# Semaphores for the two-part loads of the residual stream X and the layer-norm statistics that wait on them

A Trainium2 kernel in raw Bass, reviewed for correctness before it was run.

## The reference

~~~python
import numpy as np
import jax
import jax.numpy as jnp
def _softmax(x, axis=-1):
    return jax.nn.softmax(x, axis=axis)
def _gelu(x):
    return jax.nn.gelu(x, approximate=True)
def _silu(x):
    return jax.nn.silu(x)
def _sigmoid(x):
    return jax.nn.sigmoid(x)
def _layernorm(x, axis=-1, eps=1e-05):
    m = jnp.mean(x, axis=axis, keepdims=True)
    v = jnp.var(x, axis=axis, keepdims=True)
    return (x - m) / jnp.sqrt(v + eps)
def _scatter_add(tgt, idx, src, axis=0):
    return tgt.at[idx].add(src)
def _segment_sum(src, seg, n):
    return jax.ops.segment_sum(src, seg, n)
kernel_name = 'mk_hybrid_d1_jaxref_r4_ed8cb4'
def setup_inputs(seed: int=0):
    np.random.seed(seed)
    _w = jnp.asarray
    def _L0_attn_a_setup():
        import jax, jax.numpy as jnp
        import numpy as np
        from jax import lax
        D_MODEL = 256
        EXPAND = 2
        D_INNER = EXPAND * D_MODEL
        HEADDIM = 64
        NHEADS = D_INNER // HEADDIM
        D_STATE = 128
        D_CONV = 4
        NGROUPS = 1
        CONV_DIM = D_INNER + 2 * NGROUPS * D_STATE
        D_IN_PROJ = 2 * D_INNER + 2 * NGROUPS * D_STATE + NHEADS
        BATCH, SEQLEN = (2, 512)
        EPS = 1e-05
        def _causal_depthwise_conv(x, w, b):
            K = w.shape[1]
            xp = jnp.pad(x, ((0, 0), (K - 1, 0), (0, 0)))
            L = x.shape[1]
            out = b[None, None, :]
            for k in range(K):
                out = out + xp[:, k:k + L, :] * w[:, k][None, None, :]
            return out
        def _ssd_scan(dt, A, x, Bm, Cm):
            Bsz = x.shape[0]
            dA = jnp.exp(dt * A[None, None, :])
            dtx = dt[..., None] * x
            def step(h, inp):
                dA_t, dtx_t, B_t, C_t = inp
                h = h * dA_t[:, :, None, None] + dtx_t[..., None] * B_t[:, None, None, :]
                y = jnp.einsum('bhpn,bn->bhp', h, C_t)
                return (h, y)
            h0 = jnp.zeros((Bsz, NHEADS, HEADDIM, D_STATE), x.dtype)
            _, ys = lax.scan(step, h0, (dA.transpose(1, 0, 2), dtx.transpose(1, 0, 2, 3), Bm.transpose(1, 0, 2), Cm.transpose(1, 0, 2)))
            return ys.transpose(1, 0, 2, 3)
        key = jax.random.key(seed)
        ks = jax.random.split(key, 10)
        u = jax.random.normal(ks[0], (BATCH, SEQLEN, D_MODEL), jnp.float32)
        W_in = jax.random.normal(ks[1], (D_IN_PROJ, D_MODEL), jnp.float32) * D_MODEL ** (-0.5)
        conv_w = jax.random.normal(ks[2], (CONV_DIM, D_CONV), jnp.float32) * D_CONV ** (-0.5)
        conv_b = jnp.zeros((CONV_DIM,), jnp.float32)
        dt_bias = jnp.log(jnp.exp(jax.random.uniform(ks[3], (NHEADS,), jnp.float32, minval=0.001, maxval=0.1)) - 1.0)
        A_log = jnp.log(jax.random.uniform(ks[4], (NHEADS,), jnp.float32, minval=1.0, maxval=16.0))
        D = jnp.ones((NHEADS,), jnp.float32)
        norm_w = jnp.ones((D_INNER,), jnp.float32)
        W_out = jax.random.normal(ks[5], (D_MODEL, D_INNER), jnp.float32) * D_INNER ** (-0.5)
        return {'u': u, 'W_in': W_in, 'conv_w': conv_w, 'conv_b': conv_b, 'dt_bias': dt_bias, 'A_log': A_log, 'D': D, 'norm_w': norm_w, 'W_out': W_out}
    _L0_attn_a_in = _L0_attn_a_setup()
    def _L0_attn_b_setup():
        import jax, jax.numpy as jnp
        import numpy as np
        NUM_HEAD = 16
        HEAD_DIM = 64
        RES_DIM = 256
        LN_EPS = 1e-05
        def _layer_norm(x, w, b):
            mu = jnp.mean(x, axis=-1, keepdims=True)
            var = jnp.var(x, axis=-1, keepdims=True)
            return (x - mu) * jax.lax.rsqrt(var + LN_EPS) * w + b
        key = jax.random.key(seed)
        k1, k2, k3 = jax.random.split(key, 3)
        slen, bsz = (512, 4)
        x = jax.random.normal(k1, (slen, bsz, RES_DIM), dtype=jnp.float32)
        w_qkv = jax.random.normal(k2, (NUM_HEAD * 3 * HEAD_DIM, RES_DIM), dtype=jnp.float32) * (1.0 / np.sqrt(RES_DIM))
        w_out = jax.random.normal(k3, (RES_DIM, NUM_HEAD * HEAD_DIM), dtype=jnp.float32) * (1.0 / np.sqrt(NUM_HEAD * HEAD_DIM))
        ln_w = jnp.ones((RES_DIM,), dtype=jnp.float32)
        ln_b = jnp.zeros((RES_DIM,), dtype=jnp.float32)
        return {'x': x, 'w_qkv': w_qkv, 'w_out': w_out, 'ln_w': ln_w, 'ln_b': ln_b}
    _L0_attn_b_in = _L0_attn_b_setup()
    def _L0_ffn_setup():
        import jax, jax.numpy as jnp
        import numpy as np
        D, H, N, K = (256, 512, 8, 2)
        B, S = (4, 512)
        key = jax.random.key(seed)
        ks = jax.random.split(key, 4)
        x = jax.random.normal(ks[0], (B, S, D), dtype=jnp.float32)
        Wr = jax.random.normal(ks[1], (N, D), dtype=jnp.float32) / np.sqrt(D)
        br = jnp.zeros((N,), jnp.float32)
        Wl1 = jax.random.normal(ks[2], (N, D, 2 * H), dtype=jnp.float32) / np.sqrt(D)
        bl1 = jnp.zeros((N, 2 * H), jnp.float32)
        Wl2 = jax.random.normal(ks[3], (N, H, D), dtype=jnp.float32) / np.sqrt(H)
        bl2 = jnp.zeros((N, D), jnp.float32)
        biases_N = jnp.zeros((N,), jnp.float32)
        return {'x': x, 'Wr': Wr, 'br': br, 'Wl1': Wl1, 'bl1': bl1, 'Wl2': Wl2, 'bl2': bl2, 'biases_N': biases_N}
    _L0_ffn_in = _L0_ffn_setup()
    _d = {'L0_attn_a_u': _L0_attn_a_in['u'], 'L0_attn_a_W_in': _L0_attn_a_in['W_in'], 'L0_attn_a_conv_w': _L0_attn_a_in['conv_w'], 'L0_attn_a_conv_b': _L0_attn_a_in['conv_b'], 'L0_attn_a_dt_bias': _L0_attn_a_in['dt_bias'], 'L0_attn_a_A_log': _L0_attn_a_in['A_log'], 'L0_attn_a_D': _L0_attn_a_in['D'], 'L0_attn_a_norm_w': _L0_attn_a_in['norm_w'], 'L0_attn_a_W_out': _L0_attn_a_in['W_out'], 'L0_attn_b_w_qkv': _L0_attn_b_in['w_qkv'], 'L0_attn_b_w_out': _L0_attn_b_in['w_out'], 'L0_attn_b_ln_w': _L0_attn_b_in['ln_w'], 'L0_attn_b_ln_b': _L0_attn_b_in['ln_b'], 'L0_ffn_Wr': _L0_ffn_in['Wr'], 'L0_ffn_br': _L0_ffn_in['br'], 'L0_ffn_Wl1': _L0_ffn_in['Wl1'], 'L0_ffn_bl1': _L0_ffn_in['bl1'], 'L0_ffn_Wl2': _L0_ffn_in['Wl2'], 'L0_ffn_bl2': _L0_ffn_in['bl2'], 'L0_ffn_biases_N': _L0_ffn_in['biases_N']}
    _x0 = _d['L0_attn_a_u']
    _d['L0_attn_a_u'] = jax.random.normal(jax.random.fold_in(jax.random.key(seed), 1), (2, 2048, 256), dtype=_x0.dtype)
    del _x0
    return _d
def reference(L0_attn_a_u, L0_attn_a_W_in, L0_attn_a_conv_w, L0_attn_a_conv_b, L0_attn_a_dt_bias, L0_attn_a_A_log, L0_attn_a_D, L0_attn_a_norm_w, L0_attn_a_W_out, L0_attn_b_w_qkv, L0_attn_b_w_out, L0_attn_b_ln_w, L0_attn_b_ln_b, L0_ffn_Wr, L0_ffn_br, L0_ffn_Wl1, L0_ffn_bl1, L0_ffn_Wl2, L0_ffn_bl2, L0_ffn_biases_N):
    def _L0_attn_a_ref(u, W_in, conv_w, conv_b, dt_bias, A_log, D, norm_w, W_out):
        import jax, jax.numpy as jnp
        import numpy as np
        from jax import lax
        D_MODEL = 256
        EXPAND = 2
        D_INNER = EXPAND * D_MODEL
        HEADDIM = 64
        NHEADS = D_INNER // HEADDIM
        D_STATE = 128
        D_CONV = 4
        NGROUPS = 1
        CONV_DIM = D_INNER + 2 * NGROUPS * D_STATE
        D_IN_PROJ = 2 * D_INNER + 2 * NGROUPS * D_STATE + NHEADS
        BATCH, SEQLEN = (2, 512)
        EPS = 1e-05
        def _causal_depthwise_conv(x, w, b):
            K = w.shape[1]
            xp = jnp.pad(x, ((0, 0), (K - 1, 0), (0, 0)))
            L = x.shape[1]
            out = b[None, None, :]
            for k in range(K):
                out = out + xp[:, k:k + L, :] * w[:, k][None, None, :]
            return out
        def _ssd_scan(dt, A, x, Bm, Cm):
            Bsz = x.shape[0]
            dA = jnp.exp(dt * A[None, None, :])
            dtx = dt[..., None] * x
            def step(h, inp):
                dA_t, dtx_t, B_t, C_t = inp
                h = h * dA_t[:, :, None, None] + dtx_t[..., None] * B_t[:, None, None, :]
                y = jnp.einsum('bhpn,bn->bhp', h, C_t)
                return (h, y)
            h0 = jnp.zeros((Bsz, NHEADS, HEADDIM, D_STATE), x.dtype)
            _, ys = lax.scan(step, h0, (dA.transpose(1, 0, 2), dtx.transpose(1, 0, 2, 3), Bm.transpose(1, 0, 2), Cm.transpose(1, 0, 2)))
            return ys.transpose(1, 0, 2, 3)
        Bsz, L, _ = u.shape
        zxbcdt = jnp.einsum('bld,ed->ble', u, W_in)
        z = zxbcdt[..., :D_INNER]
        xBC = zxbcdt[..., D_INNER:D_INNER + CONV_DIM]
        dt = zxbcdt[..., D_INNER + CONV_DIM:]
        xBC = jax.nn.silu(_causal_depthwise_conv(xBC, conv_w, conv_b))
        x = xBC[..., :D_INNER].reshape(Bsz, L, NHEADS, HEADDIM)
        Bm = xBC[..., D_INNER:D_INNER + D_STATE]
        Cm = xBC[..., D_INNER + D_STATE:]
        dt = jax.nn.softplus(dt + dt_bias[None, None, :])
        A = -jnp.exp(A_log)
        y = _ssd_scan(dt, A, x, Bm, Cm)
        y = y + D[None, None, :, None] * x
        y = y.reshape(Bsz, L, D_INNER)
        y = y * jax.nn.silu(z)
        y = y * lax.rsqrt(jnp.mean(y * y, axis=-1, keepdims=True) + EPS) * norm_w[None, None, :]
        return jnp.einsum('ble,de->bld', y, W_out)
    def _L0_attn_b_ref(x, w_qkv, w_out, ln_w, ln_b):
        import jax, jax.numpy as jnp
        import numpy as np
        NUM_HEAD = 16
        HEAD_DIM = 64
        RES_DIM = 256
        LN_EPS = 1e-05
        def _layer_norm(x, w, b):
            mu = jnp.mean(x, axis=-1, keepdims=True)
            var = jnp.var(x, axis=-1, keepdims=True)
            return (x - mu) * jax.lax.rsqrt(var + LN_EPS) * w + b
        slen, bsz, _ = x.shape
        scale = 1.0 / np.sqrt(RES_DIM).astype(np.float32)
        x_in = _layer_norm(x, ln_w, ln_b)
        qkv = x_in @ w_qkv.T
        qkv = qkv.reshape(slen, bsz, NUM_HEAD, 3 * HEAD_DIM)
        q, k, v = jnp.split(qkv, 3, axis=-1)
        scores = jnp.einsum('ibnd,jbnd->ijbn', q, k) * scale
        attn = jax.nn.softmax(scores, axis=1)
        attn_out = jnp.einsum('ijbn,jbnd->ibnd', attn, v)
        attn_out = attn_out.reshape(slen, bsz, NUM_HEAD * HEAD_DIM)
        attn_out = attn_out @ w_out.T
        return x + attn_out
    def _L0_ffn_ref(x, Wr, br, Wl1, bl1, Wl2, bl2, biases_N):
        import jax, jax.numpy as jnp
        import numpy as np
        D, H, N, K = (256, 512, 8, 2)
        B, S = (4, 512)
        Bb, Ss, Dd = x.shape
        scores_BSN = jnp.einsum('bsd,nd->bsn', x, Wr) + br
        w_BSN = jax.nn.softmax(scores_BSN, axis=-1)
        _, idx_BSK = jax.lax.top_k(scores_BSN + biases_N[None, None, :], K)
        val_BSK = jnp.take_along_axis(w_BSN, idx_BSK, axis=-1)
        val_BSK = val_BSK / jnp.sum(val_BSK, axis=-1, keepdims=True)
        M = Bb * Ss
        x_MD = x.reshape(M, Dd)
        idx_MK = idx_BSK.reshape(M, K)
        val_MK = val_BSK.reshape(M, K)
        h_NM2H = jnp.einsum('md,ndh->nmh', x_MD, Wl1) + bl1[:, None, :]
        a_NMH, b_NMH = (h_NM2H[..., :H], h_NM2H[..., H:])
        y_NMD = jnp.einsum('nmh,nhd->nmd', jax.nn.silu(a_NMH) * b_NMH, Wl2) + bl2[:, None, :]
        ew_MN = jnp.zeros((M, N), x.dtype)
        ew_MN = ew_MN.at[jnp.arange(M)[:, None], idx_MK].set(val_MK)
        y_MD = jnp.einsum('mn,nmd->md', ew_MN, y_NMD)
        return y_MD.reshape(Bb, Ss, Dd)
    x = L0_attn_a_u
    x = x + _L0_attn_a_ref(_layernorm(x, axis=-1), L0_attn_a_W_in, L0_attn_a_conv_w, L0_attn_a_conv_b, L0_attn_a_dt_bias, L0_attn_a_A_log, L0_attn_a_D, L0_attn_a_norm_w, L0_attn_a_W_out)
    x = x + _L0_ffn_ref(_layernorm(x, axis=-1), L0_ffn_Wr, L0_ffn_br, L0_ffn_Wl1, L0_ffn_bl1, L0_ffn_Wl2, L0_ffn_bl2, L0_ffn_biases_N)
    x = x + _L0_attn_b_ref(_layernorm(x, axis=-1), L0_attn_b_w_qkv, L0_attn_b_w_out, L0_attn_b_ln_w, L0_attn_b_ln_b)
    x = x + _L0_ffn_ref(_layernorm(x, axis=-1), L0_ffn_Wr, L0_ffn_br, L0_ffn_Wl1, L0_ffn_bl1, L0_ffn_Wl2, L0_ffn_bl2, L0_ffn_biases_N)
    return x
_drawn_inputs = setup_inputs
def setup_inputs(seed=0):
    import zlib
    import numpy as np
    out = dict(_drawn_inputs(seed))
    spreads = {'L0_attn_a_conv_b': (0.0, 0.1),
     'L0_attn_a_D': (1.0, 0.2),
     'L0_attn_a_norm_w': (1.0, 0.2),
     'L0_attn_b_ln_w': (1.0, 0.2),
     'L0_attn_b_ln_b': (0.0, 0.1),
     'L0_ffn_br': (0.0, 0.1),
     'L0_ffn_bl1': (0.0, 0.1),
     'L0_ffn_bl2': (0.0, 0.1),
     'L0_ffn_biases_N': (0.0, 0.1)}
    factors = {}
    for name, (base, spread) in spreads.items():
        noise = np.random.default_rng([zlib.crc32(name.encode()), seed]).standard_normal(out[name].shape)
        drawn = base * np.exp(spread * noise) if base else spread * noise
        out[name] = jnp.asarray(drawn.astype(out[name].dtype))
    for name, factor in factors.items():
        out[name] = (out[name] * factor).astype(out[name].dtype)
    return out
~~~

## The kernel before

This version failed with a semaphore race:

~~~text
SemaphoreRace: DVE (I-238) waits for semaphore $105 loaded_x >= 16, which can be met by SP (I-52) (incremented it to 16) and also by SP (I-53) (incremented it to 32): on hardware the wait may pass after either.
~~~

Parts that the change does not touch are left out, as marked.

~~~python
import concourse.bass as bass
from concourse import mybir
from contextlib import ExitStack
B, L, D = 2, 2048, 256
P = 128
NC = L // P
NQ = B * NC
KD = D // P
H, HD = 8, 64
DI = H * HD
NS = 128
CONV = DI + 2 * NS
MC = CONV // P
TAPS = 4
E, HF = 8, 512
TOPK = 2
KF = HF // P
SLOTS_T = B * L * TOPK // P + E - 1
ST = SLOTS_T + 1
AH, AD = 16, 64
AI = AH * AD
KA = AI // P
EPS = 1e-5
NTOK = B * L
BIG = 3.0e38
MASKED = -1.0e30
C_ID, C_UP, C_ONE, C_US, C_IOTA, C_MASK = 0, 128, 256, 384, 512, 640
C_IT = 768
C_TOK = C_IT + ST
C_K128 = C_TOK + NQ
C_REV = C_K128 + NQ
C_PAD = C_REV + E
C_N = C_PAD + 1
def hybrid_block(nc: bass.Bass, u, w_in, conv_w, conv_b, dt_bias, a_log, d_skip, norm_w, w_mix_out,
                 w_qkv, w_att_out, ln_w, ln_b, w_route, b_route, w1, b1, w2, b2, bias_n, consts, out):
    f32, bf16, i32 = mybir.dt.float32, mybir.dt.bfloat16, mybir.dt.int32
    ALU = mybir.AluOpType
    ACT = mybir.ActivationFunctionType
    AX = mybir.AxisListType
    ds = bass.ds
    ctx = ExitStack()
    with ctx:
        def sb(name, cols, dt=f32):
            return ctx.enter_context(nc.sbuf_tensor(name, [P, cols], dt))
        def sem(name):
            return ctx.enter_context(nc.semaphore(name))
        X = sb("X", NQ * D)
        KEEP = sb("KEEP", NQ * D)
        W1 = sb("W1", E * KD * 2 * HF)
        W1v = W1[:, :].rearrange("p (e k n) -> p e k n", e=E, k=KD)
        CST = sb("CST", C_N)
        WR = sb("WR", KD * E)
        STATS = sb("STATS", NQ * 6)
        MEAN, RSTD, VARE, RST2 = (sb(n, NQ) for n in ("MEAN", "RSTD", "VARE", "RST2"))
        TMP = [sb(f"TMP{i}", NQ) for i in range(3)]
        ROUTE_B = sb("ROUTE_B", 2 * E)
        GATE = sb("GATE", ST)
        IDX = sb("IDX", ST, i32)
        EXPERT = sb("EXPERT", ST, i32)
        IDC = sb("IDC", 4, i32)
        PHASE = sb("PHASE", 18848)
        Xv = X[:, :].rearrange("p (q d) -> p q d", d=D)
        KEEPv = KEEP[:, :].rearrange("p (q d) -> p q d", d=D)
        STv = STATS[:, :].rearrange("p (q s) -> p q s", s=6)
        ident = CST[:, C_ID:C_ID + P]
        def carve(base):
            at = [0]
            def take(cols):
                at[0] += cols
                assert at[0] <= base.shape[1], at[0]
                return base[:, at[0] - cols:at[0]]
            return take
        BK = [ctx.enter_context(nc.psum_tensor(f"BK{i}", [P, 512], f32)) for i in range(8)]
        def spread(ap, n):
            return ap.unsqueeze(2).broadcast_to([ap.shape[0], ap.shape[1], n])
        def repeat(ap, n):
            return ap.unsqueeze(1).broadcast_to([ap.shape[0], n, ap.shape[1]])
        def need(eng, s, value):
            if not isinstance(value, int) or value > 0:
                eng.wait_ge(s, value)
        class Steps:
            def __init__(self, eng, s):
                self.eng, self.s, self.n = eng, s, 0
            def __call__(self, instruction):
                instruction.then_inc(self.s, 1)
                self.n += 1
                return self.n
            def after(self, n=None):
                self.eng.wait_ge(self.s, self.n if n is None else n)
            def clear(self):
                if self.n:
                    self.after()
                    self.eng.sem_clear(self.s)
                    self.n = 0
        bar = sem("phase_done")
        bars = {}
        def barrier(eng, gp=False):
            n = bars[id(eng)] = bars.get(id(eng), 0) + 1
            eng.drain().then_inc(bar, 1)
            eng.wait_ge(bar, 5 * n)
        dve_step, act_step, pool_step, pe_step = sem("dve_step"), sem("act_step"), sem("pool_step"), sem("pe_step")
        loaded_x, loaded_small, loaded_w1, loaded_w2 = sem("loaded_x"), sem("loaded_small"), sem("loaded_w1"), sem("loaded_w2")
        stored_x, zeroed = sem("stored_x"), sem("zeroed")
        xn_dram = nc.dram_tensor("xn_dram", [NTOK + P, D], f32, kind="Internal").ap()
        acc_dram = nc.dram_tensor("acc_dram", [NTOK + P, D], f32, kind="Internal").ap()
        take = carve(PHASE)
        WIN = take(KD * 1288).rearrange("p (k n) -> p k n", k=KD)
        WOUT = take(4 * D).rearrange("p (k n) -> p k n", k=4)
        CW = take(MC * TAPS).rearrange("p (m s) -> p m s", m=MC)
        CB = take(MC)
        DTB, ALG, DSK = take(H), take(H), take(H)
        NW = take(4)
        PA, PNC, PEC, PDT, PWD, PET = (take(NQ * H) for _ in range(6))
        XB = take(MC * 2 * 131).rearrange("p (m b t) -> p m b t", m=MC, b=2)
        ACC = take(MC * 2 * P).rearrange("p (m b t) -> p m b t", m=MC, b=2)
        XC = take(MC * 2 * P).rearrange("p (m b t) -> p m b t", m=MC, b=2)
        XTS = take(2 * D).rearrange("p (k b t) -> p k b t", k=KD, b=2)
        XS, XDT, XDEC, DX, ZS, SST = (take(2 * DI).rearrange("p (b n) -> p b n", b=2) for _ in range(6))
        BT = take(2 * NS).rearrange("p (b n) -> p b n", b=2)
        Y = take(2 * DI).rearrange("p (b n) -> p b n", b=2)
        YT = take(2 * 4 * P).rearrange("p (b k t) -> p b k t", b=2, k=4)
        LM = W1[:, (E - 1) * KD * 2 * HF:].rearrange("p (b h i) -> p b h i", b=2, h=H)
        SS = take(NQ)
        ANOW = take(2 * H).rearrange("p (b h) -> p b h", b=2)
        MB = CST[:, C_MASK:C_MASK + P].bitcast(bf16)
        identb, maskb = MB[:, 0:P], MB[:, P:2 * P]
        SP_ = [ACC.rearrange("p m b t -> p (m b t)")[:, i * 256:(i + 1) * 256] for i in range(6)]
        XNB0 = W1[:, (E - 1) * KD * 2 * HF:].rearrange("p (s n) -> p s n", s=4)
        XT0 = XDT
        take = carve(PHASE)
        W2 = take(E * KF * D).rearrange("p (e k n) -> p e k n", e=E, k=KF)
        B1 = take(E * 2 * HF).rearrange("p (e n) -> p e n", e=E)
        B2 = take(E * D).rearrange("p (e n) -> p e n", e=E)
        ftake = carve(KEEP)
        XG, YO = (ftake(2 * D).rearrange("p (b n) -> p b n", b=2) for _ in range(2))
        XTF = ftake(2 * D).rearrange("p (b k t) -> p b k t", b=2, k=KD)
        HA, HB, HT = (ftake(2 * HF).rearrange("p (b n) -> p b n", b=2) for _ in range(3))
        HTv = HT.rearrange("p b (k t) -> p b k t", t=P)
        def rstd_steps(dve, st, act_sq, act_done, n_call, mean, rstd, vare, extra=None):
            me, m2e, mo, m2o = STv[:, :, 1], STv[:, :, 2], STv[:, :, 4], STv[:, :, 5]
            t0, t1, t2 = (t[:, :] for t in TMP)
            a = st(dve.tensor_tensor(t0, me, mo, ALU.add))
            b = st(dve.tensor_tensor(t1, me, mo, ALU.subtract))
            c = st(dve.tensor_tensor(t2, m2e, m2o, ALU.add))
            st.after(a)
            st(dve.tensor_scalar(mean[:, :], t0, 0.5, None, ALU.mult))
            st.after()
            d = st(dve.tensor_tensor(t0, t1, t1, ALU.mult))
            st(dve.tensor_scalar(t2, t2, 1.0 / D, EPS, ALU.mult, ALU.add))
            st.after()
            st(dve.scalar_tensor_tensor(vare[:, :], t0, 0.25, t2, ALU.mult, ALU.add))
            st.after()
            root(dve, st, act_sq, act_done, n_call, vare[:, :], rstd[:, :])
        def root(dve, st, ready, done, n, v, r):
            dve.tensor_copy(TMP[0][:, :], v).then_inc(ready, 1)
            dve.wait_ge(done, n)
            st(dve.reciprocal(r, TMP[1][:, :]))
            st.after()
            st(dve.tensor_tensor(TMP[2][:, :], r, r, ALU.mult))
            st.after()
            st(dve.tensor_tensor(TMP[2][:, :], TMP[2][:, :], v, ALU.mult))
            st.after()
            st(dve.tensor_scalar(TMP[2][:, :], TMP[2][:, :], -0.5, 1.5, ALU.mult, ALU.add))
            st.after()
            st(dve.tensor_tensor(r, r, TMP[2][:, :], ALU.mult))
            st.after()
        root_ready, root_done = sem("root_ready"), sem("root_done")
        def load_x(sp, src, done):
            for b in range(2):
                sp.dma_start(Xv.rearrange("p (c b) d -> p c b d", b=2)[:, :, b, :],
                             src[b * L:(b + 1) * L, :].rearrange("(c p) d -> p c d", p=P)).then_inc(done, 16)
        def stats(dve, loaded):
            for b in range(2):
                dve.wait_ge(loaded, 16 * (b + 1))
                with dve.Fori(0, NC // 4) as i:
                    for j in range(4):
                        q = 8 * i + 2 * j + b
                        dve.bn_stats(STv[:, ds(q, 1), :], Xv[:, ds(q, 1), :])
            dve.drain()
        def act_root(act, n):
            act.wait_ge(root_ready, n)
            act.activation(TMP[1][:, :], TMP[0][:, :], ACT.Sqrt).then_inc(root_done, 1)
        class Norm:
            def __init__(self, tag, xnb, xt, w8, mean, rstd, keep, store):
                self.xn, self.tr, self.xt, self.pj, self.kept = (
                    sem(f"{n}_{tag}") for n in ("normed", "transposed", "xt_ready", "projected", "kept"))
                self.st = [sem(f"normed_stored{s}_{tag}") for s in range(4 if store else 0)]
                self.xnb, self.xT, self.w8, self.mean, self.rstd = xnb, xt, w8, mean, rstd
                self.keep, self.store = keep, store
        def chunks(eng, body):
            for s in range(4):
                body(0, s)
            with eng.Fori(1, NC // 4) as i:
                for s in range(4):
                    body(i, s)
        def norm_dve(dve, N):
            def body(i, s):
                c = 4 * i + s
                need(dve, N.tr, c - 3)
                if N.store:
                    need(dve, N.st[s], 16 * i)
                for b in range(2):
                    q = 2 * c + b
                    ins = dve.tensor_scalar(N.xnb[:, s, b * D:(b + 1) * D], Xv[:, ds(q, 1), :], N.mean[:, ds(q, 1)],
                                            N.rstd[:, ds(q, 1)], ALU.subtract, ALU.mult)
                ins.then_inc(N.xn, 1)
            chunks(dve, body)
        def norm_act(act, N):
            def body(i, s):
                c = 4 * i + s
                need(act, N.pj, c - 1)
                if N.keep:
                    need(act, N.kept, c - 1)
                act.wait_ge(N.tr, c + 1)
                act.activation(N.xT[:, s % 2], BK[s % 2][:, :], ACT.Copy).then_inc(N.xt, 1)
            chunks(act, body)
        def norm_pe(pe, N, dest):
            def transpose(i, s):
                c = 4 * i + s
                need(pe, N.xt, c - 1)
                pe.wait_ge(N.xn, c + 1)
                for j in range(2 * KD):
                    t = pe.transpose(BK[s % 2][:, j * P:(j + 1) * P], N.xnb[:, s, j * P:(j + 1) * P], ident)
                t.then_inc(N.tr, 1)
            def project(i, s):
                c = 4 * i + s
                pe.wait_ge(N.xt, c + 1)
                for b in range(2):
                    for k in range(KD):
# ... lines 230 to 254 left out
        M = {n: sem("mix_" + n) for n in (
# ... lines 256 to 258 left out
        R = [{n: sem(f"{n}_{f}") for n in (
            "exp_in", "exp_out", "masks", "counts", "onehot_dve", "onehot_pool", "listed", "lists", "idx",
            "gath0", "gath1", "tr", "xt", "up0", "up1", "ha", "silu", "hb", "gated", "htr", "ht", "y", "yo",
            "scat0", "scat1", "e_ready")} for f in range(2)]
        def router_scratch(base):
# ... lines 264 to 282 left out
        G = router_scratch(KEEP)
# ... lines 284 to 388 left out
        POOLS = (3, 7)
# ... lines 390 to 419 left out
        def route_pe(pe, f):
# ... lines 421 to 427 left out
            with pe.Fori(0, NQ // 4) as i:
                done = {True: 0, False: 0}
                for at in range(8):
                    pool = at in POOLS
                    done[pool] += 1
                    each = len(POOLS) if pool else 8 - len(POOLS)
                    pe.wait_ge(r["onehot_pool" if pool else "onehot_dve"], each * i + done[pool])
                    pe.matmul(BK[4][:, 0:2 * ST], g["OHR"][:, at], g["RHS"][:, at].rearrange("p j n -> p (j n)"),
                              start=False, stop=False).then_inc(r["listed"], 1)
            pe.matmul(BK[4][:, 0:2 * ST], ident, g["ZERO"], start=False, stop=True).then_inc(r["lists"], 1)
        def experts(eng_name, eng, st, f, acc):
# ... lines 439 to 449 left out
            def gather(t, p):
                need(eng, r["tr"], t - 1)
                eng.wait_ge(r["idx"], 1)
                st(eng.tensor_copy(IDC[:, p:p + 1], IDX[:, ds(t, 1)]))
# ... lines 454 to 466 left out
            def pe_transpose(t, h, p):
                need(eng, r["xt"], t)
                eng.wait_ge(gath[p], 16 * (h + 1))
                for k in range(KD):
                    i = eng.transpose(BK[4][:, k * P:(k + 1) * P], XG[:, p, k * P:(k + 1) * P], ident)
                i.then_inc(r["tr"], 1)
            def pe_up(t, p, n):
                if n == 0:
                    take_expert(p)
                e = expert(p)
                if n == 0:
                    eng.wait_ge(r["xt"], t + 1)
                need(eng, r["hb" if n else "ha"], t - 1)
                for k in range(KD):
# ... lines 481 to 499 left out
            def act_xt(t, p):
                need(eng, r["up1"], t - 1)
                eng.wait_ge(r["tr"], t + 1)
                eng.activation(XTF[:, p], BK[4][:, 0:D], ACT.Copy).then_inc(r["xt"], 1)
            def act_silu(t, p):
                eng.wait_ge(r["ha"], t + 1)
# ... lines 506 to 549 left out
                            gather(t + 3, o)
                        scatter(t, h, p)
                        st.clear()
                    if eng_name == "act":
                        act_ht(t, p)
                        if there(t + 1):
                            act_silu(t + 1, o)
                        if there(t + 2):
                            act_xt(t + 2, p)
                    if eng_name == "dve":
                        if there(t + 1):
                            dve_hidden(t + 1, o)
                        dve_out(t, h, p)
                        st.clear()
            if eng_name == "pe":
                fetch_expert(0)
                pe_transpose(0, 0, 0)
                pe_up(0, 0, 0)
                pe_up(0, 0, 1)
                pe_transpose(1, 0, 1)
            if eng_name == "pool":
                for t in range(3):
                    gather(t, t % 2)
                st.clear()
            if eng_name == "act":
                act_xt(0, 0)
                act_silu(0, 0)
                act_xt(1, 1)
            if eng_name == "dve":
                fetch_expert(0)
                dve_hidden(0, 0)
            body(0)
            with eng.Fori(1, SLOTS_T // 2 - 1) as h:
                body(h)
            body(SLOTS_T // 2 - 1)
            body(SLOTS_T // 2, (0,))
            if eng_name == "pool":
                eng.wait_ge(scat[0], 16 * (SLOTS_T // 2 + 1))
                eng.wait_ge(scat[1], 16 * (SLOTS_T // 2))
        take = carve(PHASE)
        WQKV = take(3 * KD * AI).rearrange("p (s k n) -> p s k n", s=3, k=KD)
        WAO = take(KA * D).rearrange("p (k n) -> p k n", k=KA)
        LNWB = take(2 * KD).rearrange("p (s k) -> p s k", s=2)
        XH = take(2 * D).rearrange("p (b n) -> p b n", b=2)
        XTA = take(2 * 3 * D).rearrange("p (s b k t) -> p s b k t", s=2, b=3, k=KD)
        KDF, VDF, V1S = take(HF), take(HF), take(HF)
        PRD = take(2 * HF).rearrange("p (b n) -> p b n", b=2)
        SCO = take(2 * 8)
        SMX = take(2 * 8)
        SEX = take(2 * 2 * 8).rearrange("p (j n) -> p j n", j=2)
        SPR = take(2 * 8)
        OA = take(2 * HF).rearrange("p (b n) -> p b n", b=2)
        OT = take(2 * AI).rearrange("p (b k t) -> p b k t", b=2, k=KA)
        XR = take(2 * D).rearrange("p (b n) -> p b n", b=2)
        A = {n: sem("att_" + n) for n in (
            "w", "x", "xh", "tr", "xt", "xd", "kd", "vd", "v1", "q0", "q1", "kds", "vds", "v1s", "prod", "sin", "sexp",
            "out", "otr", "ot", "po", "x3", "mix", "x3b")}
        block = ctx.enter_context(nc.Block())
        @block.sync
        def _(sp):
            load_x(sp, u, loaded_x)
            sp.dma_start(CST[:, :], consts).then_inc(loaded_small, 16)
            sp.dma_start(WIN, w_in.rearrange("(k p) n -> p k n", p=P)).then_inc(loaded_small, 16)
            sp.dma_start(WOUT, w_mix_out.rearrange("(k p) n -> p k n", p=P)).then_inc(loaded_small, 16)
            sp.dma_start(CW, conv_w.rearrange("(m p) s -> p m s", p=P)).then_inc(loaded_small, 16)
            sp.dma_start(CB, conv_b.rearrange("(m p) -> p m", p=P), allow_slow_non_contiguous=True).then_inc(loaded_small, 16)
            sp.dma_start(NW, norm_w.rearrange("(m p) -> p m", p=P), allow_slow_non_contiguous=True).then_inc(loaded_small, 16)
            for dst, src in ((DTB, dt_bias), (ALG, a_log), (DSK, d_skip), (ROUTE_B[:, 0:E], b_route),
                             (ROUTE_B[:, E:2 * E], bias_n)):
                sp.dma_start(dst, src.unsqueeze(0).broadcast_to([P, 8])).then_inc(loaded_small, 16)
            sp.dma_start(WR[:, :].rearrange("p (k n) -> p k n", k=KD),
                         w_route.rearrange("(k p) n -> p k n", p=P)).then_inc(loaded_small, 16)
            for e in range(E - 1):
                sp.dma_start(W1v[:, e], w1[e].rearrange("(k p) n -> p k n", p=P)).then_inc(loaded_w1, 16)
            barrier(sp)
            barrier(sp)
            def load_w2(n):
                sp.dma_start(W2, w2.rearrange("e (k p) n -> p e k n", p=P)).then_inc(loaded_w2, 16)
                sp.dma_start(B1, b1.unsqueeze(0).broadcast_to([P, E, 2 * HF])).then_inc(loaded_w2, 16)
                sp.dma_start(B2, b2.unsqueeze(0).broadcast_to([P, E, D])).then_inc(loaded_w2, 16)
            def store_x(dst, n):
                for b in range(2):
                    sp.dma_start(dst[b * L:(b + 1) * L, :].rearrange("(c p) d -> p c d", p=P),
                                 Xv.rearrange("p (c b) d -> p c b d", b=2)[:, :, b, :]).then_inc(stored_x, 16)
            sp.dma_start(W1v[:, E - 1], w1[E - 1].rearrange("(k p) n -> p k n", p=P)).then_inc(loaded_w1, 16)
            load_w2(0)
            barrier(sp)
            store_x(acc_dram, 0)
            norm_sp(sp, norm_f[0])
            sp.wait_ge(stored_x, 32)
            barrier(sp)
            sp.wait_ge(loaded_w2, 48)
            barrier(sp)
            load_x(sp, acc_dram, A["x"])
            for s in range(3):
                sp.dma_start(WQKV[:, s], w_qkv[s].rearrange("(k p) n -> p k n", p=P)).then_inc(A["w"], 16)
            sp.dma_start(WAO, w_att_out.rearrange("(k p) n -> p k n", p=P)).then_inc(A["w"], 16)
            for s, src in enumerate((ln_w, ln_b)):
                sp.dma_start(LNWB[:, s], src.rearrange("(k p) -> p k", p=P), allow_slow_non_contiguous=True).then_inc(A["w"], 16)
            barrier(sp)
            load_w2(1)
            store_x(out, 1)
            norm_sp(sp, norm_f[1])
            sp.wait_ge(stored_x, 64)
            barrier(sp)
            sp.wait_ge(loaded_w2, 96)
            barrier(sp)
        @block.vector
        def _(dve):
            st = Steps(dve, dve_step)
            stats(dve, loaded_x)
            rstd_steps(dve, st, root_ready, root_done, 1, MEAN, RSTD, VARE)
            st.clear()
            dve.wait_ge(loaded_small, 16 * 12)
            norm_dve(dve, norm_a)
            st(dve.tensor_copy(YT[:, 0, 0], CST[:, C_MASK:C_MASK + P]))
            st.after()
            st(dve.tensor_copy(identb, CST[:, C_ID:C_ID + P]))
            st(dve.tensor_copy(maskb, YT[:, 0, 0]))
            st(dve.memset(XB[:, :, :, 0:3], 0.0))
            st(dve.memset(SST, 0.0))
            for k in range(4):
                st(dve.tensor_scalar(WOUT[:, k, :], WOUT[:, k, :], NW[:, k:k + 1], None, ALU.mult))
            x, ax, s, w, pl, rl = SP_
            v3 = lambda ap: ap.rearrange("p (q h) -> p q h", h=H)
            dve.wait_ge(norm_a.pj, NC)
            st(dve.tensor_tensor(v3(x), v3(BK[2][:, 0:NQ * H]), repeat(DTB, NQ), ALU.add))
            st.after()
            st(dve.scalar_tensor_tensor(ax, x, -1.0, x, ALU.mult, ALU.max))
            dve.tensor_scalar(rl, x, 0.0, None, ALU.max).then_inc(M["act_in"], 1)
            dve.wait_ge(M["act_out"], 1)
            st(dve.tensor_scalar(w, ax, 2.0, None, ALU.add))
            st.after()
            st(dve.reciprocal(w, w))
            st.after()
            st(dve.tensor_tensor(s, ax, w, ALU.mult))
            st.after()
            st(dve.tensor_tensor(w, s, s, ALU.mult))
            st.after()
            st(dve.tensor_scalar(pl, w, 1.0 / 17, None, ALU.mult))
            for d in (15, 13, 11, 9, 7, 5, 3):
                st.after()
                st(dve.scalar_tensor_tensor(pl, pl, 1.0 / d, w, ALU.add, ALU.mult))
            st.after()
            st(dve.scalar_tensor_tensor(pl, pl, 1.0, s, ALU.add, ALU.mult))
            st.after()
            st(dve.scalar_tensor_tensor(PDT, pl, 2.0, rl, ALU.mult, ALU.add))
            st.after()
            st(dve.tensor_scalar(ALG, ALG, -1.0, None, ALU.mult))
# ... lines 699 to 763 left out
                                  XS[:, b].rearrange("p (h n) -> p h n", h=H),
                                  spread(PDT[:, ds(q * 8, 8)], HD), ALU.mult).then_inc(M["xdt"], 1)
            def mixer(c, n):
                ns = {}
                def some_taps(lo, hi):
                    if n is not None:
                        taps(n, lo, hi, ns)
                if n is not None:
                    dve.wait_ge(M["taken"], 3 * n + 3)
                some_taps(0, 8)
                if c is not None:
                    xdt(c, 0)
                    mask(c, 0)
                    from_state(c, 0)
                    xdt(c, 1)
                    increment(c, 0)
                some_taps(8, 10)
                if c is not None:
                    within(c, 0)
                    mask(c, 1)
                    outputs(c, 0)
                    from_state(c, 1)
                    increment(c, 1)
                    within(c, 1)
                    outputs(c, 1)
                some_taps(10, 18)
                st.clear()
            mixer(None, 0)
            mixer(0, 1)
            with dve.Fori(1, NC - 1) as c:
                mixer(c, c + 1)
            mixer(NC - 1, None)
            barrier(dve)
            st(dve.tensor_scalar(VARE[:, :], SS, 1.0 / DI, EPS, ALU.mult, ALU.add))
            st.after()
            root(dve, st, root_ready, root_done, 2, VARE[:, :], RST2[:, :])
            st.clear()
            with dve.Fori(0, NQ // 4) as i:
                added = [st(dve.scalar_tensor_tensor(Xv[:, ds(4 * i + j, 1), :], KEEPv[:, ds(4 * i + j, 1), :],
                                                     RST2[:, ds(4 * i + j, 1)], Xv[:, ds(4 * i + j, 1), :],
                                                     ALU.mult, ALU.add)) for j in range(4)]
                for j in range(4):
                    st.after(added[j])
                    st(dve.bn_stats(STv[:, ds(4 * i + j, 1), :], Xv[:, ds(4 * i + j, 1), :]))
                st.clear()
            rstd_steps(dve, st, root_ready, root_done, 3, MEAN, RSTD, VARE)
            st.clear()
            barrier(dve)
            norm_dve(dve, norm_f[0])
            dve.wait_ge(norm_f[0].pj, NC)
            route_dve(dve, st, 0)
            barrier(dve)
            dve.wait_ge(loaded_w2, 48)
            experts("dve", dve, st, 0, acc_dram)
            barrier(dve)
            stats(dve, A["x"])
            rstd_steps(dve, st, root_ready, root_done, 4, MEAN, RSTD, VARE)
            st(dve.tensor_scalar(TMP[2][:, :], VARE[:, :], -EPS, None, ALU.add))
            st.after()
            st(dve.tensor_tensor(TMP[2][:, :], TMP[2][:, :], RSTD[:, :], ALU.mult))
            st.after()
            st(dve.tensor_tensor(TMP[2][:, :], TMP[2][:, :], RSTD[:, :], ALU.mult))
            st.after()
            st(dve.tensor_scalar(VARE[:, :], TMP[2][:, :], EPS, None, ALU.add))
            st.after()
            root(dve, st, root_ready, root_done, 5, VARE[:, :], RST2[:, :])
            st(dve.tensor_tensor(RST2[:, :], RST2[:, :], RSTD[:, :], ALU.mult))
            st.clear()
            dve.wait_ge(A["w"], 96)
            def normed(c):
                for b in range(2):
                    q = 2 * c + b
                    need(dve, A["tr"], c)
                    dve.tensor_scalar(XH[:, b], Xv[:, ds(q, 1), :], MEAN[:, ds(q, 1)],
                                      RST2[:, ds(q, 1)], ALU.subtract, ALU.mult).then_inc(A["xh"], 1)
            def difference(c, s):
                dve.wait_ge(A["xt"], c + 1)
                need(dve, A["v1"], 2 * c - 2)
                dve.tensor_tensor(XTA[:, s, 2], XTA[:, s, 0], XTA[:, s, 1], ALU.subtract).then_inc(A["xd"], 1)
            def attend(c, h):
                s = 2 * c + h
                dve.wait_ge(A["kds"], s + 1)
                for b, sq in enumerate((A["q0"], A["q1"])):
                    dve.wait_ge(sq, s + 1)
                    dve.tensor_tensor(PRD[:, b], BK[1 + b][:, :], KDF, ALU.mult).then_inc(A["prod"], 1)
                for b in range(2):
                    dve.wait_ge(A["prod"], 2 * s + b + 1)
                    st(dve.tensor_reduce(SCO[:, b * 8:(b + 1) * 8], PRD[:, b].rearrange("p (h n) -> p h n", h=8),
                                         AX.X, ALU.add))
                st.after()
                scale = 1.0 / 16.0
                st(dve.tensor_scalar(SMX, SCO, scale, 0.0, ALU.mult, ALU.max))
                st.after()
                st(dve.scalar_tensor_tensor(SEX[:, 0], SCO, scale, SMX, ALU.mult, ALU.subtract))
                dve.tensor_scalar(SEX[:, 1], SMX, -1.0, None, ALU.mult).then_inc(A["sin"], 1)
                dve.wait_ge(A["sexp"], s + 1)
                st(dve.tensor_tensor(SMX, SEX[:, 0], SEX[:, 1], ALU.add))
                st.after()
                st(dve.reciprocal(SMX, SMX))
                st.after()
                st(dve.tensor_tensor(SPR, SEX[:, 0], SMX, ALU.mult))
                dve.wait_ge(A["v1s"], s + 1)
                dve.wait_ge(A["vds"], s + 1)
                st.after()
                for b in range(2):
                    need(dve, A["otr"], 2 * s + b - 1)
                    st(dve.tensor_tensor(OA[:, b].rearrange("p (h n) -> p h n", h=8),
                                         VDF.rearrange("p (h n) -> p h n", h=8),
                                         spread(SPR[:, b * 8:(b + 1) * 8], AD), ALU.mult))
                    st.after()
                    dve.tensor_tensor(OA[:, b], OA[:, b], V1S, ALU.add).then_inc(A["out"], 1)
# ... lines 875 to 911 left out
            barrier(dve)
            dve.wait_ge(loaded_w2, 96)
            experts("dve", dve, st, 1, out)
            barrier(dve)
        @block.scalar
        def _(act):
# ... lines 918 to 1017 left out
            barrier(act)
            experts("act", act, st, 0, acc_dram)
            barrier(act)
            act_root(act, 4)
            act_root(act, 5)
            act.wait_ge(A["w"], 96)
            def heads(c, s):
                act.wait_ge(A["tr"], c + 1)
                need(act, A["v1"], 2 * c - 2)
                need(act, A["xd"], c - 1)
                for k in range(KD):
                    i = act.activation(XTA[:, s, 0:2, k, :],
                                       BK[0][:, :].rearrange("p (b k t) -> p b k t", b=2, k=KD)[:, :, k, :],
                                       ACT.Identity, bias=LNWB[:, 1, k:k + 1], scale=LNWB[:, 0, k:k + 1])
                i.then_inc(A["xt"], 1)
            def copies(c, h):
                s = 2 * c + h
                act.wait_ge(A["kd"], s + 1)
                need(act, A["prod"], 2 * s)
                act.activation(KDF, BK[3][:, :], ACT.Copy).then_inc(A["kds"], 1)
                act.wait_ge(A["vd"], s + 1)
                need(act, A["out"], 2 * s)
                act.activation(VDF, BK[4][:, :], ACT.Copy).then_inc(A["vds"], 1)
                act.wait_ge(A["v1"], s + 1)
                act.activation(V1S, BK[5][:, :], ACT.Copy).then_inc(A["v1s"], 1)
            def exps(c, h):
                s = 2 * c + h
                act.wait_ge(A["sin"], s + 1)
                act.activation(SEX, SEX, ACT.Exp).then_inc(A["sexp"], 1)
            def transposed(c, h):
                s = 2 * c + h
# ... lines 1049 to 1079 left out
        def _(pool):
            st = Steps(pool, pool_step)
            st(pool.memset(DX, 0.0))
            st.after()
            for dst in (xn_dram, acc_dram, out):
                pool.dma_start(dst[NTOK:NTOK + P, :], DX[:, 0, 0:D]).then_inc(zeroed, 16)
            pool.wait_ge(zeroed, 48)
            st.clear()
            def keep(i, s):
                c = 4 * i + s
                pool.wait_ge(norm_a.xt, c + 1)
                pool.tensor_copy(KEEPv[:, ds(2 * c, 2), :], XT0[:, s % 2].rearrange("p (b d) -> p b d", b=2)
                                 ).then_inc(norm_a.kept, 1)
# ... lines 1093 to 1130 left out
            barrier(pool)
            experts("pool", pool, st, 0, acc_dram)
            barrier(pool)
            barrier(pool)
# ... lines 1135 to 1139 left out
        def _(pe):
            pe.wait_ge(loaded_small, 16 * 12)
            norm_pe(pe, norm_a, BK[2])
            pe.wait_ge(M["act_in"], 2)
# ... lines 1144 to 1260 left out
            barrier(pe)
            pe.wait_ge(loaded_w1, 16 * E)
            pe.wait_ge(loaded_w2, 48)
            st = Steps(pe, pe_step)
            experts("pe", pe, st, 0, acc_dram)
            barrier(pe)
            pe.wait_ge(A["w"], 96)
            def heads(c):
                pe.wait_ge(A["xh"], 2 * c + 2)
                need(pe, A["xt"], c)
                need(pe, A["ot"], 4 * c - 4)
                for b in range(2):
                    for k in range(KD):
                        i = pe.transpose(BK[0][:, (2 * b + k) * P:(2 * b + k + 1) * P], XH[:, b, k * P:(k + 1) * P], ident)
                i.then_inc(A["tr"], 1)
            def project(c, par, h, parts):
                s = 2 * c + h
                pe.wait_ge(A["xt"], c + 1)
                for bank, lhs, w, done, free, n in ((1, 0, 0, "q0", "prod", 2 * s), (2, 1, 0, "q1", "prod", 2 * s),
                                                    (3, 2, 1, "kd", "kds", s), (4, 2, 2, "vd", "vds", s),
                                                    (5, 1, 2, "v1", "v1s", s))[parts]:
                    need(pe, A[free], n)
                    if done == "kd":
                        pe.wait_ge(A["xd"], c + 1)
                    for k in range(KD):
                        i = pe.matmul(BK[bank][:, :], XTA[:, par, lhs, k, :], WQKV[:, w, k, h * HF:(h + 1) * HF],
                                      start=k == 0, stop=k == KD - 1)
                    i.then_inc(A[done], 1)
            def transposed(c, h, last=False):
                s = 2 * c + h
                for b in range(2):
                    need(pe, A["ot"], 2 * s + b - 1)
                    if b == 1:
                        pe.wait_ge(A["xt"], c + 1 if h or last else c + 2)
                    pe.wait_ge(A["out"], 2 * s + b + 1)
                    for k in range(4):
# ... lines 1297 to 1328 left out
            barrier(pe)
            pe.wait_ge(loaded_w2, 96)
            experts("pe", pe, st, 1, out)
            barrier(pe)
# ... lines 1333 to 1349 left out
def kernel(**inputs):
# ... lines 1351 to 1370 left out
    args = [nc.dram_tensor(k, v.shape, _mybir.dt.from_np(v.dtype), kind="ExternalInput").ap() for k, v in arrays.items()]
    args.append(nc.dram_tensor("out_0", (NTOK + P, D), _mybir.dt.float32, kind="ExternalOutput").ap())
# ... lines 1373 to 1376 left out
~~~

## The change

The residual stream X comes from DRAM as two DMAs, one per batch half, once at the start and once again before attention. Each DMA now raises a semaphore of its own, `loaded_x[b]` or `reloaded_x[b]`. `stats` waits for exactly the half it is about to read. The `bn_stats` of half 0 can then run while half 1 is still landing, and every wait names one transfer.

~~~diff
--- before.py
+++ after.py
@@ -98,9 +98,10 @@
             n = bars[id(eng)] = bars.get(id(eng), 0) + 1
             eng.drain().then_inc(bar, 1)
             eng.wait_ge(bar, 5 * n)
         dve_step, act_step, pool_step, pe_step = sem("dve_step"), sem("act_step"), sem("pool_step"), sem("pe_step")
-        loaded_x, loaded_small, loaded_w1, loaded_w2 = sem("loaded_x"), sem("loaded_small"), sem("loaded_w1"), sem("loaded_w2")
+        loaded_small, loaded_w1, loaded_w2 = sem("loaded_small"), sem("loaded_w1"), sem("loaded_w2")
+        loaded_x, reloaded_x = ([sem(f"{n}{b}") for b in range(2)] for n in ("loaded_x", "reloaded_x"))
         stored_x, zeroed = sem("stored_x"), sem("zeroed")
         xn_dram = nc.dram_tensor("xn_dram", [NTOK + P, D], f32, kind="Internal").ap()
         acc_dram = nc.dram_tensor("acc_dram", [NTOK + P, D], f32, kind="Internal").ap()
         take = carve(PHASE)
@@ -167,12 +168,12 @@
         root_ready, root_done = sem("root_ready"), sem("root_done")
         def load_x(sp, src, done):
             for b in range(2):
                 sp.dma_start(Xv.rearrange("p (c b) d -> p c b d", b=2)[:, :, b, :],
-                             src[b * L:(b + 1) * L, :].rearrange("(c p) d -> p c d", p=P)).then_inc(done, 16)
+                             src[b * L:(b + 1) * L, :].rearrange("(c p) d -> p c d", p=P)).then_inc(done[b], 16)
         def stats(dve, loaded):
             for b in range(2):
-                dve.wait_ge(loaded, 16 * (b + 1))
+                dve.wait_ge(loaded[b], 16)
                 with dve.Fori(0, NC // 4) as i:
                     for j in range(4):
                         q = 8 * i + 2 * j + b
                         dve.bn_stats(STv[:, ds(q, 1), :], Xv[:, ds(q, 1), :])
@@ -601,9 +602,9 @@
         OA = take(2 * HF).rearrange("p (b n) -> p b n", b=2)
         OT = take(2 * AI).rearrange("p (b k t) -> p b k t", b=2, k=KA)
         XR = take(2 * D).rearrange("p (b n) -> p b n", b=2)
         A = {n: sem("att_" + n) for n in (
-            "w", "x", "xh", "tr", "xt", "xd", "kd", "vd", "v1", "q0", "q1", "kds", "vds", "v1s", "prod", "sin", "sexp",
+            "w", "xh", "tr", "xt", "xd", "kd", "vd", "v1", "q0", "q1", "kds", "vds", "v1s", "prod", "sin", "sexp",
             "out", "otr", "ot", "po", "x3", "mix", "x3b")}
         block = ctx.enter_context(nc.Block())
         @block.sync
         def _(sp):
@@ -639,9 +640,9 @@
             sp.wait_ge(stored_x, 32)
             barrier(sp)
             sp.wait_ge(loaded_w2, 48)
             barrier(sp)
-            load_x(sp, acc_dram, A["x"])
+            load_x(sp, acc_dram, reloaded_x)
             for s in range(3):
                 sp.dma_start(WQKV[:, s], w_qkv[s].rearrange("(k p) n -> p k n", p=P)).then_inc(A["w"], 16)
             sp.dma_start(WAO, w_att_out.rearrange("(k p) n -> p k n", p=P)).then_inc(A["w"], 16)
             for s, src in enumerate((ln_w, ln_b)):
@@ -815,9 +816,9 @@
             barrier(dve)
             dve.wait_ge(loaded_w2, 48)
             experts("dve", dve, st, 0, acc_dram)
             barrier(dve)
-            stats(dve, A["x"])
+            stats(dve, reloaded_x)
             rstd_steps(dve, st, root_ready, root_done, 4, MEAN, RSTD, VARE)
             st(dve.tensor_scalar(TMP[2][:, :], VARE[:, :], -EPS, None, ALU.add))
             st.after()
             st(dve.tensor_tensor(TMP[2][:, :], TMP[2][:, :], RSTD[:, :], ALU.mult))
~~~

## The check

The check is the build for the chip, then a run in the instruction-level simulator with its race detector on. The run must end, and the outputs must be finite and agree with the reference within bounds. The ways it can end:

A. it passes
B. a data race: two accesses to the same memory (SBUF, PSUM or DRAM) that nothing orders, a PSUM bank conflict among them
C. a semaphore race: a wait that different increments can meet, or an increment or clear that is not ordered with a wait and can change what the wait sees
D. deadlock or hang: instructions wait on each other for ever, whether the build finds the cycle, the simulator stops, or the run times out
E. NaN or inf turns up in an output or on the way
F. wrong values: finite, but they differ from the reference by more than the check allows
G. a read of memory that was never written or still holds another tile's data, or an access out of bounds
H. the build refuses the kernel: no space, an operand or instruction that the hardware rules do not allow, or a check of the builder such as low-precision accumulation
I. the chip stops the program with an error

## The review, before the run

**The reported race.** Both halves used to raise one semaphore, and DVE waited for 16 and then 32. The Trainium skill's DMA page says that one DMA's completion count comes from up to 16 engines that finish independently, so two DMAs in flight can fill each other's count. Now `.then_inc(done[b], 16)` raises four semaphores once each. `dve.wait_ge(loaded[b], 16)` runs once per semaphore, so only one DMA can meet each wait. None of the four is cleared or used again. Closed.

**Bytes under the overlap.** DMA b writes `Xv...[:, :, b, :]`, that is, q of parity b. `bn_stats` reads `q = 8 * i + 2 * j + b` for i and j in 0..3, which covers the 16 q of that parity. Half 0's reads and half 1's writes interleave but share no byte. Only a detector that compares bounding ranges would object.

**Reuse of X at the reload.** `load_x(sp, acc_dram, reloaded_x)` follows SP's fifth barrier.
- Earlier readers of X include `norm_dve`, which ends before a barrier, and `store_x(acc_dram, 0)`, closed by `sp.wait_ge(stored_x, 32)`.
- The scatters into acc_dram are closed by Pool's waits: 16·36 on scat0 and 16·35 on scat1. The 71 slots split into 36 even and 35 odd.

**STATS to `rstd_steps`.** `bn_stats` carries no increment, but `dve.drain()` stands before the first read. `root` pairs `root_ready` and `root_done` by call number.

**Other DMA semaphores, looking for the same fault.**
- `loaded_small`: 6 + 5 + 1 = 12 DMAs, waited at 192, the full count.
- `loaded_w1`: 7 + 1 DMAs, waited at 128.
- `loaded_w2`: three DMAs per round, waited at 48 and 96. The second round is issued only after barriers that follow the first wait.
- `stored_x`: 32, then 64, the second pair issued after the first wait.
- `zeroed`: 3 DMAs, waited at 48. `A["w"]`: 3 + 1 + 2 = 6, waited at 96.
- `gath0`/`gath1`: gathers 0 and 2 share gath0. Gather 2 needs `tr >= 1`, and PE raises tr only after its wait for gath0 at 16. Ordered.
- `normed_stored`: one per slot s. DVE waits 16·i before it refills the slot.

**Norm pipeline.** XNB has four slots (`tr >= c - 3`). xT and the BK[0]/BK[1] pair have two (`pj`, `kept` and `xt` at c - 1). These counts match.

**Attention.** KDF waits for `prod >= 2s`, VDF for `out >= 2s`, and XTA for `v1 >= 2c - 2` and `xd >= c - 1`. The visible waits match the buffer depths. BK[0] looks shared between `heads` and the b = 1 transposes; `ot >= 4c - 4` and `xt >= c + 2` would cover that.

**PHASE overlay.** Mixer carving ends at 18846 of 18848. SS sits at 18798, above the 18432 columns that W2, B1 and B2 overwrite, so reading SS after the second barrier is safe.

**Names and space.** `A["x"]` is gone, and both of its visible users now name `reloaded_x`. A use in an omitted line would raise KeyError. The change adds two semaphores net. The old loaded_x was the sixth created and got $105, which suggests numbering from 100. The visible total is about 114 plus the mixer's, whose names fill three omitted lines. With 256 hardware semaphores that leaves about 42 for the mixer. Probably enough, but not proved.

**Numerics.** Unchanged. Roots get a Newton step, softplus uses an atanh series, and the two-position softmax becomes a difference form. Router top-2 flips are a small standing risk.

**Least trust.** The old failure came at DVE's first load wait, so that run did not vouch for what follows. Omitted mixer, router and scatter code could hold an unordered access. In particular, successive accumulating scatters may hit the same token row, and the lines that should order them are omitted.

Chances: A 0.69, B 0.08, C 0.07, D 0.02, E 0.01, F 0.06, G 0.02, H 0.04, I 0.01

Forecast: A

## The result

The version passed the check.

## Why

**What the earlier run decides.** The version before stopped on `loaded_x`: DVE's wait for 16 could be met by SP's I-52 or by I-53. In that version only `load_x` raised `loaded_x`, once per trip of `for b in range(2)`. The two instructions are therefore the loads of half 0 and half 1. The change touches only these loads, the same pair at the reload, and the waits on them, and the new version passes, so the reported fault lay in this pair.

**The waits now.** `.then_inc(done[b], 16)` gives each of the four loads a semaphore of its own. `dve.wait_ge(loaded[b], 16)` asks for that semaphore's full count. Only one DMA raises it, so no other increment can meet the wait.
- Had the wait kept `16 * (b + 1)`, half 1 would wait for 32 on a semaphore that reaches only 16, and DVE would hang.
- Had the reload used `loaded_x` again, both semaphores would already stand at 16. The second `stats` could start before the reload had landed.

Neither variant was run.

**Overlap inside X.** While `bn_stats` reads half 0, half 1 may still be landing. The DMA writes `[:, :, b, :]` of a (c, b) view, and the reads use `q = 8 * i + 2 * j + b`. Four trips of i and four values of j give the 16 q of one parity, so the two sides share no byte. A q without its `+ b` would read the same half twice and leave the odd half of STATS unwritten.

**X before the reload.** SP issues `load_x(sp, acc_dram, reloaded_x)` after its fifth barrier. The store that read X is closed by `sp.wait_ge(stored_x, 32)`. The scatters into `acc_dram` are closed by Pool's waits: with 71 slots, 16·36 on `scat[0]` and 16·35 on `scat[1]`.

**After the loads.** The `bn_stats` carry no increment. `dve.drain()` at the end of `stats` stands between them and the first read of STATS in `rstd_steps`. `normed` and `norm_dve` read X on the same engine after those waits, so they need no load wait of their own.

**Shared semaphores that stay.** `loaded_small` is raised by twelve DMAs, but its visible waits ask for `16 * 12`, the full sum, which no subset can reach. `A["w"]` (six DMAs, 96) and `zeroed` (three, 48) work the same way. `loaded_w2` and `stored_x` are waited on at 48 then 96 and at 32 then 64. In each case the second group is issued only after a wait for the first group has passed. A wait for a partial sum while the rest is in flight would bring the old message back.

**What stays open.** The pass covers the mixer, the router and the scatters, but many of their lines are left out, so their ordering cannot be explained here. In particular, nothing shown tells what orders successive accumulating scatters to one token row. Whether the old `A["x"]` would have been reported too is not known, since that run stopped earlier. It had the same shape: one semaphore, two DMAs, waits for 16 and 32.

## On a chip

The Trainium skill's page "ScalarE: Activation LUTs" gives Sqrt a loose error budget, so the norms on a chip rest on the single Newton step in `root`, and a close router score could pick another expert; no chip run is shown. Whether the accumulating scatters stay apart on a chip rests on nothing shown, because the lines that order them are left out.

## The review in hindsight

The forecast was right. The deciding step was to take the tool message literally, two DMAs on one semaphore with a wait for part of the sum, and to check that each of the four new semaphores is raised once, waited on once, and neither cleared nor used again.

The next useful step was to hunt for the same fault elsewhere. The review set increments against waits for `loaded_small`, `loaded_w1`, `loaded_w2`, `stored_x`, `zeroed`, `A["w"]` and the gathers, and found that each wait asks for the full sum or separates the groups. That matters because the earlier run stopped at the wait on `loaded_x` and said nothing of the others.

The remaining doubt went to the scatters, the router and the mixer, many of whose lines are left out; it was fair to leave it open. The semaphore total was an estimate, labelled as one, and the build accepted the kernel. The result contradicts no step of the review.

## What to carry to other kernels

When several DMAs in flight raise one semaphore, a wait for less than the full sum of all of them does not tell which transfer has landed; it can be met by the wrong one. The Trainium skill's page "DMA: Bandwidth & Descriptors" asks for one semaphore per in-flight slot for this reason. When splitting such a semaphore, change the wait value along with it, and give a later reload new semaphores, a higher wait value, or a clear that is ordered after the old waits and before the new increments and the new wait, since a wait for 16 on a count that already stands at 16 holds nothing back. After mending one such wait, check every other DMA semaphore in the kernel, because the run that reported it stopped there.
